# A change to a kernel

A Trainium2 kernel in raw Bass. Each change is traced through the code before it is run; then its result is given, and at the end why.

## The inputs

From the reference program:

~~~python
kernel_name = 'mk_xattn_seq_d4_seqx_r4_3a11d9'
~~~

The reference program's inputs, by name, type and shape:

~~~text
x: float32 [8, 112, 512]
ctx_1024: float32 [8, 375, 256]
pos_1xS: int32 [1, 112]
mask_BxS_ik0: int32 [8, 112]
mask_BxS2_bk0: bool [8, 375]
L0_xattn_ln_in_w: float32 [512]
L0_xattn_ln_post_attn_w: float32 [512]
L0_xattn_ln_post_cross_w: float32 [512]
L0_xattn_v_qkv: float32 [512, 1536]
L0_xattn_l_qkv: float32 [512, 1536]
L0_xattn_v_dense: float32 [512, 512]
L0_xattn_l_dense: float32 [512, 512]
L0_xattn_cq_w: float32 [512, 256]
L0_xattn_ckv_w: float32 [256, 512]
L0_xattn_cdense_w: float32 [256, 512]
L0_xattn_v_gate: float32 [512, 1376]
L0_xattn_v_up: float32 [512, 1376]
L0_xattn_v_down: float32 [1376, 512]
L0_xattn_l_gate: float32 [512, 1376]
L0_xattn_l_up: float32 [512, 1376]
L0_xattn_l_down: float32 [1376, 512]
L1_xattn_ln_q_g: float32 [512]
L1_xattn_ln_q_b: float32 [512]
L1_xattn_Wq: float32 [512, 1024]
L1_xattn_Wkv: float32 [256, 2048]
L1_xattn_Wo: float32 [1024, 512]
L1_xattn_attn_gate: float32 [1]
L1_xattn_ln_ff_g: float32 [512]
L1_xattn_ln_ff_b: float32 [512]
L1_xattn_W1: float32 [512, 2048]
L1_xattn_W2: float32 [2048, 512]
L1_xattn_ff_gate: float32 [1]
L2_xattn_W_mem: float32 [512, 256]
L2_xattn_W_gate: float32 [512, 1024]
L2_xattn_b_gate: float32 [512]
L2_xattn_norm_w: float32 [512]
L3_xattn_ln_q_g: float32 [512]
L3_xattn_ln_q_b: float32 [512]
L3_xattn_Wq: float32 [512, 1024]
L3_xattn_Wkv: float32 [256, 2048]
L3_xattn_Wo: float32 [1024, 512]
L3_xattn_attn_gate: float32 [1]
L3_xattn_ln_ff_g: float32 [512]
L3_xattn_ln_ff_b: float32 [512]
L3_xattn_W1: float32 [512, 2048]
L3_xattn_W2: float32 [2048, 512]
L3_xattn_ff_gate: float32 [1]
~~~

## The kernel

This version passes the check below. Parts that the changes do not touch are left out, as marked.

~~~python
from contextlib import ExitStack
import concourse.bass as bass
from concourse import mybir
F32 = mybir.dt.float32
F32R = mybir.dt.float32r
U8 = mybir.dt.uint8
I32 = mybir.dt.int32
ALU = mybir.AluOpType
ACT = mybir.ActivationFunctionType
AX_X = mybir.AxisListType.X
P = 128
SCRATCH = 1024
B, S, D = 8, 112, 512
T = B * S
HALF = T // 2
BPH = B // 2
KD = D // P
S2, CC, KEYS = 375, 256, 125
KC = CC // P
CH = S2 // KEYS
NH = 16
ITILES = 11
INNER = 1024
FF = 2048
BLOCKS = 8
SLOT = BLOCKS * P
RAW_RING = 3
RING = 4
# ... lines 29 to 35 stand in the diff
          ("Wq3", 4), ("Wo3", 4), ("ff3", 16)]
STORED0 = {}
N_STORED = 0
for _name, _n in STORED:
# ... lines 40 to 59 left out
def per_batch(L):
    out = []
    for b in range(2, B):
# ... lines 63 to 76 left out
USES = [u for u in WORK if u[1] not in ("q1", "q3") + MASKINGS]
# ... lines 78 to 81 left out
RING_USES = [u for u in SPLITS if u[1][:2] not in ("kv", "ct", "q1", "q3")]
# ... lines 83 to 87 left out
C_ID, C_MEAN, C_ROT, C_COS, C_SIN, C_CAUSAL, C_POS, C_EVEN, C_ODD, C_H4, C_H8, C_END = (
# ... lines 89 to 94 left out
class PoolPlan:
    def __init__(self):
        self.n = 0
        self.count = {"act": 0, "dve": 0}
        self.tiles = {}
        self.order = []
    def add(self, key, who):
        self.count[who] += 1
        self.tiles[key] = (self.n, who, self.count[who])
        self.order.append((who, self.count[who]))
# ... lines 105 to 118 stand in the diff
        self.recip = sem(name + "_recip")
        self.scaled = sem(name + "_scaled")
        self.turned = sem(name + "_turned")
        self.probs_out = sem(name + "_probs_out")
        self.summed = sem(name + "_summed")
        self.out = sem(name + "_out")
        self.k_high = sem(name + "_k_high")
        self.mask_in = [sem(f"{name}_mask_in{i}") for i in range(2)]
        self.masked = sem(name + "_masked")
def build(nc, xT, ctxF, ctxK, kmask, tt, ttT, pos, walls, vecs, gates, consts, outT):
    ctx = ExitStack()
    with ctx:
        place = [SCRATCH + 128]
        def at(name, shape, dt, offset):
            return nc.alloc_sbuf_tensor_at(name, shape, dt, offset=offset)
        def sb(name, shape, dt=F32):
            size = 1 if dt == U8 else 4
            for d in shape[1:]:
                size *= d
            offset = place[0]
            place[0] += -(-size // 32) * 32
            return at(name, shape, dt, offset)
        def sem(name):
            return ctx.enter_context(nc.semaphore(name))
        raw = sb("raw", [P, RAW_RING, SLOT])
        wh = sb("wh", [P, RING, SLOT], F32R)
        wl = sb("wl", [P, RING, SLOT], F32R)
# ... lines 146 to 154 left out
        nh_ = sb("nh", [P, KD, T], F32R)
        nl_ = sb("nl", [P, KD, T], F32R)
        ol8 = at("ol8", [P, INNER // P, T], F32R, o_f)
        fused = at("fused", [P, KD, T], F32, o_f)
        o_q = place[0]
        q1 = sb("q1", [P, INNER // P, T])
        qT = at("qT", [P, KD, T], F32, o_q)
        kT = at("kT", [P, KD, T], F32, o_q + 4 * KD * T)
        qch = at("qch", [P, KC, T], F32R, o_q)
        qcl = at("qcl", [P, KC, T], F32R, o_q + 4 * KC * T)
        kv0h = at("kv0h", [P, KC * 2 * CC], F32R, o_q + 8 * KC * T)
        kv0l = at("kv0l", [P, KC * 2 * CC], F32R, o_q + 8 * KC * T + 8 * KC * CC)
        oh8 = at("oh8", [P, INNER // P, T], F32R, o_q)
        hw = at("hw", [P, KC, T], F32, o_q)
        pc = at("pc", [P, KC, T], F32, o_q + 4 * KC * T)
        mc = at("mc", [P, KD, T], F32, o_q + 8 * KC * T)
        o_k = place[0]
        kk = sb("kk", [P, 2, 2, 376], F32R)
        v1 = sb("v1", [P, 2, CH, 2 * P])
        ctxt = at("ctxt", [P, 4, CH * CC], F32, o_k)
        place[0] = max(place[0], o_k + 4 * 4 * CH * CC)
        o_c = place[0]
        ctxh = sb("ctxh", [P, 2, KC, 376], F32R)
        ctxl = sb("ctxl", [P, 2, KC, 376], F32R)
        ctxb = at("ctxb", [P, 2, KC, 376], F32, o_c)
        mask8 = sb("mask8", [S, 2, S2], U8)
        maskf = sb("maskf", [S, 2, S2])
        vm = sb("vm", [P, B, S])
        vml = sb("vml", [P, B, S])
        vmT = sb("vmT", [S, 2, B])
        o_s = place[0]
# ... lines 186 to 197 stand in the diff
        sinT = sb("sinT", [P, S])
        gate_in = sb("gate_in", [P, 4])
        gate_t = sb("gate_t", [P, 4])
        o_p = place[0]
        pick = sb("pick", [P, S])
        onehot = at("onehot", [S, S], F32, o_p)
        nmin = sb("nmin", [S, NPROB])
        rsum = sb("rsum", [S, NPROB])
        rinv = sb("rinv", [S, NPROB])
# ... lines 207 to 217 stand in the diff
        probs = [probs_t[:, i, :] for i in range(NPROB)]
        probsT = [probsT_t[:, i, :] for i in range(NTURN)]
        psum = ctx.enter_context(nc.psum_tensor("psum", [P, 8, 512], F32))
        def pool_bank(n):
# ... lines 222 to 226 left out
        pv_bank = psum[:, 7, :]
        ident = cst[:, C_ID:C_ID + P]
        mean_w = cst[:, C_MEAN:C_MEAN + P]
        rot_w = cst[:, C_ROT:C_ROT + P]
        causal = cst[0:S, C_CAUSAL:C_CAUSAL + S]
# ... lines 232 to 262 left out
        chain = sem("chain")
# ... lines 264 to 267 left out
        sq_used = sem("sq_used")
        summed_up = sem("summed_up")
        std_used = sem("std_used")
        normed = sem("normed")
# ... lines 272 to 280 stand in the diff
        order = [(nn, half) for nn in range(5) for half in range(2)] + [
            (5, 0), (6, 0), (5, 1), (6, 1), (7, 0), (7, 1)]
        turn_of = {key: i for i, key in enumerate(order)}
        ln_turn = {key: i for i, key in enumerate([o for o in order if NORMS[o[0]][0] == "ln"])}
        split_turn = {key: i for i, key in enumerate([o for o in order if o[0] != 5])}
        def norm_done(eng, nn, half, k=KD - 1):
            eng.wait_ge(normed, turn_of[nn, half] * KD + k + 1)
        def tile_done(eng, key):
            _, who, count = plan.tiles[key]
            eng.wait_ge(emptied[who], count)
        def hcols(half):
            return slice(half * HALF, (half + 1) * HALF)
        def bcols(b):
            return slice(b * S, (b + 1) * S)
# ... lines 295 to 301 left out
        def qk_order(hooks):
            seq = []
            for group in range(2):
                for half in range(2):
                    for m in range(4 * group, 4 * group + 4):
# ... lines 307 to 383 left out
        def keys_of(i):
            return kk[:, i % 3] if i % 3 < 2 else kk2
        block = ctx.enter_context(nc.Block())
        @block.tensor
        def _(pe):
# ... lines 389 to 394 left out
            def product(out, pairs):
                for i, (lhsT, rhs) in enumerate(pairs):
                    last = nc.tensor.matmul(out, lhsT, rhs, start=(i == 0), stop=(i == len(pairs) - 1))
                return last
            def product3(out, quads):
                n = len(quads)
                for i, (ah, al, bh, bl) in enumerate(quads):
                    nc.tensor.matmul(out, ah, bh, start=(i == 0), stop=False)
                    nc.tensor.matmul(out, ah, bl, start=False, stop=False)
                    last = nc.tensor.matmul(out, al, bh, start=False, stop=(i == n - 1))
                return last
            def product3_early(out, quads, nn, half):
# ... lines 407 to 411 left out
                for i, (ah, al, bh, bl) in enumerate(quads):
                    norm_done(pe, nn, half, i)
                    last = nc.tensor.matmul(out, ah, bl, start=False, stop=(i == n - 1))
# ... lines 415 to 443 left out
            def stage(name, rhs_of, nblocks, who, mpc, ready=None, nn=None):
# ... lines 445 to 448 left out
                for j, it in enumerate(seq):
# ... lines 450 to 461 left out
                    for e in range(len(who)):
# ... lines 463 to 466 left out
                        if name in PLAIN:
                            last = product(out, [(w[:, blk[i]], rhs_of(half, i)) for i in range(nblocks)])
                        else:
                            quads = [(w[0][:, blk[i]], w[1][:, blk[i]], *rhs_of(half, i)) for i in range(nblocks)]
                            if nn is not None and first and e == 0:
                                last = product3_early(out, quads, nn, half)
                            else:
                                last = product3(out, quads)
                        last.then_inc(tile_ready, 1)
# ... lines 476 to 481 left out
            def mlp(name, nn):
                nt = HIDDEN[name]
                def down(half, i):
# ... lines 485 to 498 left out
                    for m in range(KD):
# ... lines 500 to 503 left out
                        last = nc.tensor.matmul(out, w[1][:, blk], ah, start=False, stop=(i == nt - 1))
                    last.then_inc(acc_step, 1)
# ... lines 506 to 508 left out
                for j, it in enumerate(items):
# ... lines 510 to 514 left out
                    src = [(nh_[:, k, hcols(half)], nl_[:, k, hcols(half)]) for k in range(KD)]
                    for e in range(2 if name == "mlp" else 1):
# ... lines 517 to 519 left out
                        if m == 0 and e == 0:
                            last = product3_early(pool_bank(n)[:, 0:HALF], quads, nn, half)
                        else:
                            last = product3(pool_bank(n)[:, 0:HALF], quads)
                        last.then_inc(tile_ready, 1)
# ... lines 525 to 530 left out
            def project(a, kind, i, part):
# ... lines 532 to 536 left out
                w = [t[:, 0:KC * 2 * width].rearrange("p (k n) -> p k n", k=KC) for t in both_w]
# ... lines 538 to 542 left out
                if kind == "K":
                    cols = slice(g * P, (g + 1) * P)
                    last = product3(pool_bank(n)[:, 0:376], [(w[0][:, k, cols], w[1][:, k, cols], c[0][:, k, :], c[1][:, k, :])
                                                             for k in range(KC)])
                else:
                    cols = slice(width + g * 2 * P, width + (g + 1) * 2 * P)
                    for j in ((0, 1), (2,))[part]:
                        keys = slice(j * KEYS, (j + 1) * KEYS)
                        last = product3(pool_bank(n)[0:KEYS, j % 2 * 2 * P:(j % 2 + 1) * 2 * P],
                                        [(c[0][:, k, keys], c[1][:, k, keys], w[0][:, k, cols], w[1][:, k, cols])
                                         for k in range(KC)])
                last.then_inc(tile_ready, 1)
            def scores(a, s):
                b, h = s // a.nh, s % a.nh
                out = s_bank(s)[:, 0:a.nk]
                if a is att_self:
                    ops = [(qm[:, b % 2, h // 4, h % 4, :], kT[:, h // 4, bcols(b)])]
                elif a is att_c0:
                    q = [qmx[:, b % 2, i, h // 8, h % 8, :] for i in range(2)]
                    k = [kk[:, s // 8 % 2, i, :] for i in range(2)]
                    ops = [(*q, *k)]
# ... lines 564 to 574 stand in the diff
                        pe.wait_ge(laid_out, b + 1)
                    elif a is att_2:
                        pe.wait_ge(ctx2_in[b % 2], 16 * (b // 2 + 1))
                        tile_done(pe, ("mem", 1, 1))
                    elif a is att_c0:
                        pe.wait_ge(laid_out, B + b + 1)
                if a.mask == "keys" and s % 8 == 0:
                    pe.wait_ge(split_l, SPLIT_NO[0, "q" + a.name[-1], s // 8] + 1)
                if a.k_heads and s % a.k_heads == 0:
                    tile_done(pe, (a.name, "K", s // a.k_heads, 0))
                if s >= 2:
                    pe.wait_ge(a.maxed if a.mask else a.exped, s - 1)
                if a is att_c0:
                    product3(s_bank(s)[:, 0:376], ops).then_inc(a.scored, 1)
                elif a.k_heads:
                    product(s_bank(s)[:, 0:376], ops).then_inc(a.scored, 1)
                else:
                    product(out, ops).then_inc(a.scored, 1)
            def turn(a, s):
                g = s // a.group
                pe.wait_ge(a.scaled, s + 1)
                if g >= 2 and s % a.group == 0:
                    pe.wait_ge(a.probs_out, g - 1)
                for c in range(a.chunks):
                    o = (s % a.group + c) * S
# ... lines 600 to 636 stand in the diff
                    begin_tile(("vproj", b, e), ("act", "dve")[e])
                n = plan.n - 1
                h_, l_ = chunk("v", 2 * e + k // 2)
                cols = slice((k % 2) * D, (k % 2) * D + D)
                out = pool_bank(n)[0:S, :]
                high, low = nh_[:, k, bcols(b)], nl_[:, k, bcols(b)]
                nc.tensor.matmul(out, high, h_[:, cols], start=(k == 0), stop=False)
                nc.tensor.matmul(out, high, l_[:, cols], start=False, stop=False)
                last = nc.tensor.matmul(out, low, h_[:, cols], start=False, stop=(k == KD - 1))
                if k == KD - 1:
                    last.then_inc(tile_ready, 1)
                    if b == B - 1:
# ... lines 649 to 655 stand in the diff
                            project(a, *unit)
                        if a is att_self and s % 2 == 0 and s // NH + 1 < B:
# ... lines 658 to 665 stand in the diff
            def rotate(i):
                pe.wait_ge(raw_qk, i + 1)
                n = begin_tile(("rot", i), "dve")
                nc.tensor.matmul(pool_bank(n)[:, 0:HALF], rot_w, scr[:, i % 2, :],
# ... lines 670 to 675 left out
            attention(att_self)
            stage("dense", nhl, KD, ("dve", "dve"), 1,
                  ready=lambda half, m: pe.wait_ge(att_self.out, att_self.steps // 4))
            for unit in projected(att_c0, -1):
                project(att_c0, *unit)
            stage("cq", nhl, KD, ("dve",), 2, nn=1)
            attention(att_c0)
            stage("cdense", nhl, KC, ("dve",), 4, ready=lambda half, m: pe.wait_ge(att_c0.out, att_c0.steps // 8))
            mlp("mlp", 2)
            for L, a, nq, nf in ((1, att_1, 3, 4), (3, att_3, 6, 7)):
                for unit in projected(a, -1):
                    project(a, *unit)
# ... lines 688 to 694 stand in the diff
                          ready=lambda half, m: pe.wait_ge(acc_used, mlp_out("ff1", half) + KD))
                    attention(att_2)
                    stage("memT", lambda half, i: pc[:, i, hcols(half)], KC, ("act",), 4,
                          ready=lambda half, m: pe.wait_ge(att_2.out, B))
                    stage("gate", lambda half, i: (x if i < KD else mc)[:, i % KD, hcols(half)], 8, ("act",), 1,
                          ready=lambda half, m: tile_done(pe, ("memT", 1, KD - 1)))
        @block.scalar
        def _(act):
            given = [0]
            def empty(key):
                n, who, count = plan.tiles[key]
                given[0] += 1
                assert who == "act" and count == given[0]
                act.wait_ge(tile_ready, n + 1)
                return pool_bank(n)
            def norm_part(nn, half, part):
                kind, wname, bname, e = NORMS[nn]
                if part == "s":
                    for k in range(KD):
# ... lines 714 to 716 left out
                        elif k < KD - 1:
                            act.wait_ge(centred, ln_turn[nn, half] * (KD - 1) + k + 1)
                        else:
                            tile_done(act, ("mean", nn, half))
                        if i >= 2:
                            act.wait_ge(sq_used, i - 1)
                        src = norm_src(nn)[:, k, hcols(half)] if kind == "rms" else xc[:, k, :]
                        nc.scalar.activation(sq[:, i % 2, :], src, ACT.Square).then_inc(sq_ready, 1)
# ... lines 725 to 739 left out
            def stage(name, each):
                for it in SEQ[name]:
# ... lines 742 to 747 left out
                    elif each:
                        each(it[1], it[2])
            def context(a, b):
                if a is att_2:
                    act.dma_start(ctxb[:, b % 2, :, 0:S2], ctxF[b]).then_inc(ctx2_in[b % 2], 16)
                elif a.mask == "keys":
# ... lines 754 to 756 left out
            def project(a, kind, i, part):
                if kind == "K":
# ... lines 759 to 761 left out
                    if i >= a.k_slots:
                        act.wait_ge(a.scored, a.k_heads * (i - a.k_slots + 1))
                    if a is att_c0:
                        nc.scalar.copy(kk[:, i % 2, 0, :], bank[:, 0:376]).then_inc(a.k_high, 1)
                    else:
                        for h in range(2):
                            own = slice(64 * h, 64 * h + 64)
                            last = nc.scalar.copy(keys_of(i)[own, h, :], bank[own, 0:376])
                        last.then_inc(a.k_high, 1)
# ... lines 771 to 777 stand in the diff
            def attention(a):
                for s in range(a.steps + LAG):
                    if s < a.steps:
                        act.wait_ge(a.maxed, s + 1)
                        if s >= NPROB:
                            act.wait_ge(a.turned, s - NPROB + 1)
                        src = masked_s[s % 2][:, 0:a.nk] if a.mask else s_bank(s)[:, 0:a.nk]
                        nc.scalar.activation(probs[s % NPROB][:, 0:a.nk], src, ACT.Exp, scale=-1.0,
                                             bias=nmin[:, s % NPROB:s % NPROB + 1],
                                             accum_out=rsum[:, s % NPROB:s % NPROB + 1]).then_inc(a.exped, 1)
                        for unit in projected(a, s):
                            project(a, *unit)
                        if a is att_self and s % 8 == 7 and s // NH + 1 < B:
                            values(s // NH + 1, s % NH // 8)
                        if a.mask == "keys" and s % NH == NH - 1 and s // NH + 2 < B:
                            context(a, s // NH + 2)
                        if a is att_2 and s + 2 < B:
                            context(a, s + 2)
                    t = s - LAG
                    if t >= 0 and t % a.group == a.group - 1:
# ... lines 798 to 808 stand in the diff
            for half in range(2):
                act.dma_start(x[:, :, hcols(half)], xT[:, :, hcols(half)]).then_inc(x_in[half], 16)
            act.dma_start(gate_in[:, :], gates.partition_broadcast(P)).then_inc(gate_in_s, 16)
            act.wait_ge(eps_done, 2)
# ... lines 813 to 817 left out
            def values(b, e):
# ... lines 819 to 821 left out
                if b >= 2:
                    tile_done(act, ("vproj", b - 2, 1))
# ... lines 824 to 826 left out
            attention(att_self)
            stage("dense", None)
            for unit in projected(att_c0, -1):
                project(att_c0, *unit)
# ... lines 831 to 839 left out
            def hidden(name):
                nt = HIDDEN[name]
                def high(g, src):
# ... lines 843 to 846 left out
                    nc.scalar.copy(hid_h[:, g % 2, :], src).then_inc(hid_high, 1)
                def each(half, m):
                    g = hid_no(name, half, m)
                    if name == "mlp" and m >= 1:
                        high(g - 1, scr[:, 2 + (g - 1) % 2, :])
                    bank = empty((name, half, m, 0))
                    if name == "mlp":
# ... lines 854 to 856 left out
                        if m == nt - 1:
                            high(g, scr[:, 2 + g % 2, :])
                    else:
# ... lines 860 to 862 left out
                        tile_done(act, (name, half, m, 0))
                        high(g, scr[:, g % 2, :])
                return each
            stage("mlp", hidden("mlp"))
            for L, a in ((1, att_1), (3, att_3)):
                for unit in projected(a, -1):
                    project(a, *unit)
                def wq(half, m, L=L):
                    bank = empty((f"Wq{L}", half, m))
                    nc.scalar.mul(q1[:, m, hcols(half)], bank[:, 0:HALF], -0.125).then_inc(emptied["act"], 1)
                stage(f"Wq{L}", wq)
                attention(a)
# ... lines 875 to 881 stand in the diff
                stage(f"ff{L}", hidden(f"ff{L}"))
                if L == 1:
                    def memp(half, m):
# ... lines 885 to 887 left out
                    attention(att_2)
                    act.wait_ge(att_1.masked, B)
                    for b in range(2):
                        context(att_3, b)
# ... lines 892 to 905 left out
        def _(dve):
            given = [0]
            links = [0]
            def link(ins):
                links[0] += 1
                ins.then_inc(chain, 1)
                return links[0]
# ... lines 913 to 922 left out
            def norm_part(nn, half, part):
# ... lines 924 to 926 left out
                if part == "a":
                    sum_free(nn, half, "m")
                    x_ready(dve, nn, half, 0)
                    for k in range(1, KD):
                        x_ready(dve, nn, half, k)
                        ins = nc.vector.tensor_add(total[:, :], x[:, 0, cols] if k == 1 else total[:, :], x[:, k, cols])
                        if k < KD - 1:
                            dve.wait_ge(chain, link(ins))
# ... lines 935 to 954 left out
                elif part == "f":
# ... lines 956 to 963 left out
                    for k in range(KD + 1):
                        if k < KD:
                            if kind == "rms":
                                x_ready(dve, nn, half, k)
                            src = x[:, k, cols] if kind == "rms" else xc[:, k, :]
                            nc.vector.scalar_tensor_tensor(xc[:, k, :], src, w[:, k:k + 1], rstd[:, :],
                                                           ALU.mult, ALU.mult).then_inc(nraw, 1)
                        if k >= 1:
                            j = k - 1
                            dve.wait_ge(nhigh, split_turn[nn, half] * KD + j + 1)
                            high = nh_[:, j, cols].bitcast(F32)
                            if kind == "rms":
                                ins = nc.vector.tensor_sub(nl_[:, j, cols], xc[:, j, :], high)
                            else:
                                bias = vec[:, VECS.index(bname), j:j + 1]
                                ins = nc.vector.scalar_tensor_tensor(nl_[:, j, cols], xc[:, j, :], bias, high,
                                                                     ALU.add, ALU.subtract)
                            ins.then_inc(normed, 1)
            def stage(name, each):
                for it in SEQ[name]:
                    if it[0] == "norm":
                        norm_part(*it[1:])
                    elif each and it[0] == "tile":
                        each(it[1], it[2])
            def residual(name, gate=None):
                def each(half, m):
                    bank = empty((name, half, m))
                    xs = x[:, m, hcols(half)]
                    if gate is None:
                        ins = nc.vector.tensor_add(xs, bank[:, 0:HALF], xs)
                    else:
                        ins = nc.vector.scalar_tensor_tensor(xs, bank[:, 0:HALF], gate_t[:, gate:gate + 1], xs,
                                                             ALU.mult, ALU.add)
# ... lines 997 to 1010 stand in the diff
                    dve.wait_ge(chain, link(nc.vector.tensor_scalar(src, pv_bank[:, 0:S], cst[:, C_EVEN:C_EVEN + 1], None,
# ... lines 1012 to 1019 stand in the diff
            def project(a, kind, i, part):
                if kind == "V":
                    return
                bank = empty((a.name, kind, i, part))
                dve.wait_ge(a.k_high, i + 1)
                if a is att_c0:
                    last = nc.vector.tensor_sub(kk[:, i % 2, 1, :], bank[:, 0:376], kk[:, i % 2, 0, :].bitcast(F32))
                else:
                    for h in range(2):
                        own, other = slice(64 * h, 64 * h + 64), slice(64 - 64 * h, 128 - 64 * h)
                        last = nc.vector.tensor_sub(keys_of(i)[other, h, :], bank[own, 0:376],
                                                    keys_of(i)[own, h, :].bitcast(F32))
                last.then_inc(emptied["dve"], 1)
            def values(b, e):
                if not e:
                    return
                bank = empty(("vproj", b, 1))
                tile_done(dve, ("vproj", b, 0))
# ... lines 1038 to 1044 stand in the diff
                        nc.vector.reciprocal(rinv[:, r % NPROB:r % NPROB + 1], rsum[:, r % NPROB:r % NPROB + 1])\
                            .then_inc(a.recip, 1)
                    if s < a.steps:
                        b, h = s // a.nh, s % a.nh
                        col = nmin[:, s % NPROB:s % NPROB + 1]
                        dve.wait_ge(a.scored, s + 1)
                        if a.mask:
                            if a.mask == "keys" and h == 0:
# ... lines 1053 to 1058 left out
                            m = causal if a.mask == "causal" else maskf[:, b % 2, :]
                            nc.vector.tensor_tensor_reduce(out=masked_s[s % 2][:, 0:a.nk], in0=s_bank(s)[:, 0:a.nk],
                                                           in1=m, scale=1.0, scalar=BIG, op0=ALU.add, op1=ALU.min,
                                                           accum_out=col).then_inc(a.maxed, 1)
                        else:
# ... lines 1064 to 1070 stand in the diff
                        values(r // NH + 1, r % NH // 8)
# ... lines 1072 to 1080 stand in the diff
            nc.vector.memset(eps[:, 0:1], 1e-6).then_inc(eps_done, 1)
            nc.vector.memset(eps[:, 1:2], 1e-5).then_inc(eps_done, 1)
            posf = scr[0:S, 1, 0:S]
            wrap = scr[0:S, 2, 128:128 + S]
            dve.wait_ge(pos_in, 16)
            dve.wait_ge(cst_in, 16)
            dve.wait_ge(chain, link(nc.vector.tensor_copy(posf, scr[0:S, 3, 0:S].bitcast(I32))))
            dve.wait_ge(chain, link(nc.vector.tensor_scalar(wrap, posf, 0.0, float(S), ALU.is_lt, ALU.mult)))
            dve.wait_ge(chain, link(nc.vector.tensor_add(posf, posf, wrap)))
            dve.wait_ge(chain, link(nc.vector.tensor_scalar(wrap, posf, 0.0, float(S - 1), ALU.max, ALU.min)))
            nc.vector.tensor_scalar(onehot[:, :], wrap, cst[0:S, C_POS:C_POS + 1], None, ALU.is_equal)\
                .then_inc(onehot_done, 1)
            tti = vself[:, 0:T].bitcast(I32).rearrange("p (b s) -> p b s", b=B)
            one = vself[:, T:2 * T].rearrange("p (b s) -> p b s", b=B)
            dve.wait_ge(tt_in, 16)
            link(nc.vector.tensor_scalar(one, tti, 1.0, None, ALU.is_equal))
            link(nc.vector.memset(vm[:, :, :], 0.0))
            dve.wait_ge(chain, links[0])
            dve.wait_ge(chain, link(nc.vector.tensor_mul(vm[:, :, 0:S - 1], one[:, :, 0:S - 1], one[:, :, 1:S])))
            link(nc.vector.tensor_scalar(vml[:, :, :], vm[:, :, :], -1.0, 1.0, ALU.mult, ALU.add))
            dve.wait_ge(ttT_in, 16)
            ttf = scr[0:S, 2, 0:2 * B]
            tti2 = scr[0:S, 2, 2 * B:4 * B].bitcast(I32)
            dve.wait_ge(chain, link(nc.vector.tensor_scalar(ttf, tti2, 1.0, None, ALU.is_equal)))
            nc.vector.tensor_mul(vmT[:, 0, :], ttf[:, 0:B], ttf[:, B:2 * B]).then_inc(vmT_done, 1)
# ... lines 1106 to 1108 left out
            def part_of(name, half, m, e, scale, out):
# ... lines 1110 to 1112 left out
                dve.wait_ge(chain, n)
                dve.sem_inc(emptied["dve"], 1)
            def rope(i):
# ... lines 1116 to 1130 left out
                dve.wait_ge(chain, links[0])
# ... lines 1132 to 1149 left out
            def dense(half, m):
                xs = x[:, m, hcols(half)]
                for e in range(2):
# ... lines 1153 to 1155 left out
                    if e == 0:
                        dve.wait_ge(chain, link(ins))
# ... lines 1158 to 1171 left out
            def hidden(name, gate=None):
                nt = HIDDEN[name]
                def low(g, src):
                    dve.wait_ge(hid_high, g + 1)
                    nc.vector.tensor_sub(hid_l[:, g % 2, :], src, hid_h[:, g % 2, :].bitcast(F32)).then_inc(hid_low, 1)
                def each(half, m):
                    g = hid_no(name, half, m)
                    if name == "mlp":
# ... lines 1180 to 1183 left out
                        dve.wait_ge(chain, link(nc.vector.tensor_mul(scr[:, g % 2, :], scr[:, g % 2, :], mine)))
# ... lines 1185 to 1196 left out
                    if m == nt - 1:
                        dve.wait_ge(acc_step, g + 1)
                        for k in range(KD):
# ... lines 1200 to 1202 left out
                            else:
                                ins = nc.vector.scalar_tensor_tensor(xs, acc, gate_t[:, gate:gate + 1], xs,
# ... lines 1205 to 1209 left out
            for L, a in ((1, att_1), (3, att_3)):
# ... lines 1211 to 1216 left out
                if L == 1:
# ... lines 1218 to 1220 left out
                    def fuse(half, m):
# ... lines 1222 to 1225 left out
                        dve.wait_ge(chain, link(nc.vector.tensor_mul(t, scr[:, i % 2, :], mc[:, m, cols])))
# ... lines 1227 to 1229 left out
        def _(pool):
            def projected_all(a, b):
                return 1 + max(plan.tiles[a.name, "K", (b + 1) * NH // a.k_heads - 1, 0][0],
                               plan.tiles[a.name, "V", (b + 1) * NH // a.v_heads - 1, 1][0])
            def slot(u):
# ... lines 1235 to 1237 left out
                if name[:3] == "ctx":
# ... lines 1239 to 1241 left out
                    if c < 2 and a is att_3:
                        pool.wait_ge(att_2.scored, B)
                    if c >= 2:
                        pool.wait_ge(tile_ready, projected_all(a, c - 2))
                    src = raw[:, n % RAW_RING, 0:KC * S2].rearrange("p (k n) -> p k n", k=KC)
                    return src, ctxh[:, c % 2, :, 0:S2], ctxl[:, c % 2, :, 0:S2]
                chunk_raw = raw[:, n % RAW_RING, :]
                if name == "kv0":
                    pool.wait_ge(att_self.scored, att_self.steps)
                    return chunk_raw, kv0h[:, :], kv0l[:, :]
                if name[:2] == "kv":
                    if name == "kv1":
                        pool.wait_ge(att_c0.scored, att_c0.steps)
                    else:
                        pool.wait_ge(tile_ready, projected_all(att_1, B - 1))
                    cols = slice(c * SLOT, (c + 1) * SLOT)
# ... lines 1258 to 1262 left out
            steps = [0]
            def split_queries(u):
# ... lines 1265 to 1267 left out
                tile_done(pool, ("W" + name, b // BPH, 7))
                if i == 0:
                    norm_done(pool, {"q1": 3, "q3": 6}[name], 1)
                if i >= 2:
                    pool.wait_ge(ATT[name[-1]].scored, 8 * (i - 1))
                def step(ins):
                    steps[0] += 1
                    ins.then_inc(q_step, 1)
                    pool.wait_ge(q_step, steps[0])
                if n_split >= 1:
                    pool.wait_ge(split_l, n_split)
                for h in range(2):
                    own, other = slice(64 * h, 64 * h + 64), slice(64 - 64 * h, 128 - 64 * h)
                    src = q1[own, 4 * g:4 * g + 4, bcols(b)]
                    step(nc.gpsimd.tensor_scalar(qd[own, i % 2, h], src, 1.0, 1.0, ALU.mult, ALU.mult))
# ... lines 1283 to 1291 stand in the diff
                if name == "mself":
                    pool.wait_ge(rope_done, 8)
                    if b >= 2:
                        pool.wait_ge(att_self.scored, NH * (b - 1))
# ... lines 1296 to 1302 stand in the diff
                    work = [(qmx[:, b % 2, i, :, j, :], t[:, :, bcols(b)].bitcast(F32), C_H8 + j)
                            for j in range(8) for i, t in enumerate((qch, qcl))]
                for dst, src, col in work:
                    last = nc.gpsimd.tensor_scalar(dst, src, cst[:, col:col + 1], None, ALU.mult)
                last.then_inc(laid_out, 1)
            pool.wait_ge(cst_in, 16)
            for u in WORK:
# ... lines 1310 to 1314 left out
                if u[1] in ("q1", "q3"):
# ... lines 1316 to 1318 left out
                src, high, low = slot(u)
                nc.gpsimd.tensor_scalar(high, src, 1.0, 1.0, ALU.mult, ALU.mult).then_inc(split_h, 1)
                pool.wait_ge(split_h, n + 1)
                nc.gpsimd.tensor_tensor(low, src, high.bitcast(F32), ALU.subtract).then_inc(split_l, 1)
        @block.sync
        def _(sp):
            sp.dma_start(scr[0:S, 3, 0:S].bitcast(I32), pos.partition_broadcast(S)).then_inc(pos_in, 16)
            sp.dma_start(cst[:, :], consts).then_inc(cst_in, 16)
            sp.dma_start(vself[:, 0:T].bitcast(I32), tt.partition_broadcast(P)).then_inc(tt_in, 16)
            sp.dma_start(scr[0:S, 2, 2 * B:4 * B].bitcast(I32), ttT).then_inc(ttT_in, 16)
            for n, (use, name, c) in enumerate(USES):
                if n >= RAW_RING:
                    last = USES[n - RAW_RING]
                    if last[1] in PLAIN:
                        sp.wait_ge(*chunk_last[last])
                    else:
                        sp.wait_ge(split_l, SPLIT_NO[last] + 1)
                if name[:3] == "ctx":
                    src = ctxF[c].rearrange("p k n -> p (k n)")
                    sp.dma_start(raw[:, n % RAW_RING, 0:KC * S2], src).then_inc(raw_in[n % RAW_RING], 16)
# ... lines 1339 to 1433 left out
    after = np.concatenate([types[1:], np.zeros_like(types[:1])])
# ... lines 1435 to 1456 left out
~~~

## The check

Each version is built for the chip and then run in the instruction-level simulator with its race detector on. The run must end, and the outputs must be finite and agree with the reference within bounds. A version can fail by a data race, a semaphore race, a deadlock, NaN or inf, wrong values, a read of memory that it has not written, or a refusal by the build. The simulator fills memory that was never written with NaN and refuses most reads of bytes that still belong to an earlier tile. The race detector takes semaphore waits and drains, with what follows from them, as order. Queue order serves between TensorE's matmuls and transposes, except in the row-tile case below; on another engine it does not order a compute instruction's write after an earlier compute instruction's read, whatever the distance. It also counts as data races, when nothing orders them, two engines on one PSUM bank and 32-partition quadrant, reads included; two matmuls from different row tiles of one tiling mode into one bank and quadrant; and two Pool instructions in which different Q7 cores both read or both write the same 16 partitions, the cores being counted from each operand's start partition. A wait on an engine's compute instruction covers its earlier compute instructions. Most reads of SBUF or PSUM bytes last written under another tensor's name are refused, padding included.

## Change 1, to the kernel above

~~~diff
--- before.py
+++ after.py
@@ -29,7 +29,7 @@
 BIG = 3.4028234663852886e38
 LAG = 2
 NPROB = 3
-NTURN = 3
+NTURN = 5
 POOL = 3
 STORED = [("qk", 8), ("v", 4), ("dense", 4), ("kv0", 1), ("cq", 1), ("cdense", 1), ("gu", 22), ("down", 11),
           ("kv1", 4), ("Wq1", 4), ("Wo1", 4), ("kv3", 4), ("ff1", 16), ("mem", 1), ("memT", 1), ("gate", 4),
@@ -105,14 +105,15 @@
         self.n += 1
         return self.n - 1
 class Attention:
-    def __init__(self, name, nh, nk, group, pvgroup, mask, k_heads, v_heads, sem):
-        self.name, self.nh, self.nk, self.group, self.pvgroup, self.mask = name, nh, nk, group, pvgroup, mask
+    def __init__(self, name, nh, nk, group, outgroup, mask, k_heads, v_heads, sem):
+        self.name, self.nh, self.nk, self.group, self.outgroup, self.mask = name, nh, nk, group, outgroup, mask
         self.chunks = 1 if nk <= P else CH
         self.kw = nk // self.chunks
         self.steps = B * nh
         self.k_heads, self.v_heads = k_heads, v_heads
         self.k_slots = 3 if mask == "keys" else 2
-        self.pvlag = LAG + group + 1
+        self.quad = min(4, nh)
+        self.turn_w = max(group, self.chunks) * S
         self.scored = sem(name + "_scored")
         self.maxed = sem(name + "_maxed")
         self.exped = sem(name + "_exped")
@@ -186,12 +187,15 @@
         scr = sb("scr", [P, 4, HALF])
         xc = sb("xc", [P, KD, HALF])
         qd = at("qd", [P, 2, 2, 4, S], F32R, o_s)
-        ql = at("ql", [P, 2, 4, S], F32R, o_s + 4 * 16 * S)
-        kk2 = at("kk2", [P, 2, 376], F32R, o_s + 6 * 16 * S)
+        ql = at("ql", [P, 2, 2, 4, S], F32R, o_s + 4 * 16 * S)
+        o_n = place[0]
         sq = sb("sq", [P, 2, HALF])
         total = sb("total", [P, HALF])
         std = sb("std", [P, HALF])
         rstd = sb("rstd", [P, HALF])
+        probsT_t = at("probsT_t", [P, NTURN, 4 * S], F32, o_n)
+        assert 4 * NTURN * 4 * S <= place[0] - o_n
+        kk2 = sb("kk2", [P, 2, 376], F32R)
         cst = sb("cst", [P, C_END])
         vec = sb("vec", [P, len(VECS), KD])
         cosT = sb("cosT", [P, S])
@@ -207,11 +211,11 @@
         eps = sb("eps", [P, 2])
         o_a = place[0]
         masked_t = sb("masked_t", [S, 2, S2])
-        probs_t = sb("probs_t", [S, NPROB, S2])
-        probsT_t = sb("probsT_t", [P, NTURN, 4 * S])
+        probs_t = sb("probs_t", [S, NPROB, 376])
         hid_h = at("hid_h", [P, 2, HALF], F32R, o_a)
         hid_l = at("hid_l", [P, 2, HALF], F32R, o_a + 8 * HALF)
         vtmp = at("vtmp", [S, 2, D], F32, o_s)
+        print('PLACE', place[0])
         assert place[0] <= 229344, place[0]
         vS = vself[0:S, :].rearrange("p (b d) -> p b d", b=B)
         masked_s = [masked_t[:, i, :] for i in range(2)]
@@ -272,9 +276,9 @@
         centred = sem("centred")
         att_self = Attention("self", NH, S, 4, 4, "causal", 0, 0, sem)
         att_c0 = Attention("cross0", NH, S2, 1, 8, None, 8, 16, sem)
-        att_1 = Attention("cross1", NH, S2, 1, 2, "keys", 2, 4, sem)
+        att_1 = Attention("cross1", NH, S2, 1, 4, "keys", 2, 4, sem)
         att_2 = Attention("memory", 1, S2, 1, 1, None, 0, 0, sem)
-        att_3 = Attention("cross3", NH, S2, 1, 2, "keys", 2, 4, sem)
+        att_3 = Attention("cross3", NH, S2, 1, 4, "keys", 2, 4, sem)
         ATT = {"0": att_c0, "1": att_1, "3": att_3}
         plan = PoolPlan()
         chunk_last = {}
@@ -564,11 +568,9 @@
                 elif a is att_2:
                     ops = [(hw[:, k, bcols(b)], ctxb[:, b % 2, k, 0:S2]) for k in range(KC)]
                 else:
-                    r = slice(64 * (h % 2), 64 * (h % 2) + 64)
-                    both_q, low_q = qd[:, s // 8 % 2, h % 2, h // 2 % 4, :], ql[r, s // 8 % 2, h // 2 % 4, :]
-                    t = keys_of(s // 2)
-                    k = t[:, h % 2, :]
-                    ops = [(both_q, k), (low_q, t[r, h % 2, :])]
+                    high_q, low_q = [t[:, s // 8 % 2, h % 2, h // 2 % 4, :] for t in (qd, ql)]
+                    k = keys_of(s // 2)[:, h % 2, :]
+                    ops = [(high_q, k), (low_q, k)]
                 if h == 0:
                     if a is att_self:
                         pe.wait_ge(rope_done, 16)
@@ -600,37 +602,47 @@
                     last = nc.tensor.transpose(t_bank(g)[0:a.kw, o:o + S],
                                                probs[s % NPROB][:, c * a.kw:(c + 1) * a.kw], ident[0:S, 0:S])
                 last.then_inc(a.turned, 1)
-            def weigh(a, s):
-                b, h = s // a.nh, s % a.nh
-                g = s // a.group
-                pe.wait_ge(a.probs_out, g + 1)
-                if a is att_self and h == 0:
+            def weigh(a, u):
+                s0 = u * a.quad
+                b, h0 = s0 // a.nh, s0 % a.nh
+                p = s0 // a.outgroup
+                pe.wait_ge(a.probs_out, (u + 1) * a.quad // a.group)
+                if a is att_self and h0 == 0:
                     tile_done(pe, ("vproj", b, 1))
-                if a.v_heads and s % a.v_heads == 0:
-                    tile_done(pe, (a.name, "V", s // a.v_heads, 1))
-                if s % a.pvgroup == 0 and s >= a.pvgroup:
-                    pe.wait_ge(a.out, s // a.pvgroup)
-                pT = probsT[g % NTURN]
-                if a is att_self:
-                    last = nc.tensor.matmul(pv_bank[32 * (h % 4):32 * (h % 4) + 32, 0:S], vS[:, b, 32 * h:32 * h + 32],
-                                            pT[0:S, (h % 4) * S:(h % 4 + 1) * S], start=True, stop=True)
-                elif a is att_c0:
-                    j = h // 2
-                    o = 32 * (j % 4)
-                    for c in range(CH):
-                        last = nc.tensor.matmul(pv_bank[o:o + 32, h % 2 * S:(h % 2 + 1) * S], v1[0:KEYS, b % 2, c, 32 * j:32 * j + 32],
-                                                pT[0:KEYS, c * S:(c + 1) * S], start=(c == 0), stop=(c == CH - 1))
-                elif a is att_2:
+                if a.v_heads and s0 % a.v_heads == 0:
+                    tile_done(pe, (a.name, "V", s0 // a.v_heads, 1))
+                if s0 % a.outgroup == 0 and p >= 1:
+                    pe.wait_ge(a.out, p)
+                if a is att_2:
                     pe.wait_ge(ctxt_in[b % 4], 16 * (b // 4 + 1))
+                    pT = probsT[s0 % NTURN]
                     for e in range(KC):
                         last = product(pv_bank[:, e * S:(e + 1) * S],
                                        [(ctxt[0:KEYS, b % 4, c * CC + e * P:c * CC + (e + 1) * P], pT[0:KEYS, c * S:(c + 1) * S])
                                         for c in range(CH)])
-                else:
-                    o, ov = 64 * (h % 2), 64 * (h % 4)
+                    last.then_inc(a.summed, 1)
+                    return
+                if a is att_self:
+                    pT = probsT[u % NTURN]
+                    for j in range(4):
+                        h = h0 + j
+                        last = nc.tensor.matmul(pv_bank[32 * j:32 * j + 32, 0:S], vS[:, b, 32 * h:32 * h + 32],
+                                                pT[0:S, j * S:(j + 1) * S], start=True, stop=True)
+                    last.then_inc(a.summed, 1)
+                    return
+                for pair in ((0, 2), (1, 3)) if a is att_c0 else ((0, 1), (2, 3)):
                     for c in range(CH):
-                        last = nc.tensor.matmul(pv_bank[o:o + 64, 0:S], v1[0:KEYS, s // 4 % 2, c, ov:ov + 64],
-                                                pT[0:KEYS, c * S:(c + 1) * S], start=(c == 0), stop=(c == CH - 1))
+                        for i in pair:
+                            h = h0 + i
+                            pT = probsT[(s0 + i) % NTURN][0:KEYS, c * S:(c + 1) * S]
+                            if a is att_c0:
+                                o, w, ov, col = 32 * (h // 2 % 4), 32, 32 * (h // 2), h % 2
+                            else:
+                                o, w, ov, col = 64 * (h % 2), 64, 64 * (h % 4), h // 2 % 2
+                            slot = s0 // a.v_heads % 2
+                            last = nc.tensor.matmul(pv_bank[o:o + w, col * S:(col + 1) * S],
+                                                    v1[0:KEYS, slot, c, ov:ov + w], pT,
+                                                    start=(c == 0), stop=(c == CH - 1))
                 last.then_inc(a.summed, 1)
             def values(b, e, k):
                 if k == 0:
@@ -649,7 +661,7 @@
                         for c in (2 * e, 2 * e + 1):
                             chunk_last[(0, "v", c)] = (tile_ready, plan.n)
             def attention(a):
-                for s in range(a.steps + a.pvlag):
+                for s in range(a.steps + LAG + 2):
                     if s < a.steps:
                         scores(a, s)
                         for unit in projected(a, s):
@@ -658,8 +670,9 @@
                             values(s // NH + 1, s % NH // 8, s % 8 // 2)
                     if 0 <= s - LAG < a.steps:
                         turn(a, s - LAG)
-                    if s >= a.pvlag:
-                        weigh(a, s - a.pvlag)
+                    w = s - LAG - 1
+                    if 0 <= w < a.steps and w % a.quad == a.quad - 1:
+                        weigh(a, w // a.quad)
             pe.wait_ge(cst_in, 16)
             def nhl(half, i):
                 return nh_[:, i, hcols(half)], nl_[:, i, hcols(half)]
@@ -688,7 +701,7 @@
                 stage(f"Wq{L}", nhl, KD, ("act",), 2, nn=nq)
                 attention(a)
                 stage(f"Wo{L}", lambda half, i: (oh8[:, i, hcols(half)], ol8[:, i, hcols(half)]), 8, ("dve",), 1,
-                      ready=lambda half, m, a=a: pe.wait_ge(a.out, a.steps // 2))
+                      ready=lambda half, m, a=a: pe.wait_ge(a.out, a.steps // a.outgroup))
                 mlp(f"ff{L}", nf)
                 if L == 1:
                     stage("mem", lambda half, i: x[:, i, hcols(half)], KD, ("act",), 2,
@@ -771,7 +784,7 @@
                     return
                 bank = empty((a.name, kind, i, part))
                 if i >= 2:
-                    act.wait_ge(a.summed, a.v_heads * (i - 1))
+                    act.wait_ge(a.summed, a.v_heads * (i - 1) // a.quad)
                 w = (2, 1)[part] * 2 * P
                 dst = v1[0:KEYS, i % 2, 2 * part:2 * part + (2, 1)[part], :]
                 nc.scalar.copy(dst.rearrange("p c n -> p (c n)"), bank[0:KEYS, 0:w]).then_inc(emptied["act"], 1)
@@ -798,11 +811,12 @@
                         g = t // a.group
                         act.wait_ge(a.turned, t + 1)
                         if g >= NTURN:
-                            act.wait_ge(a.summed, (g - NTURN + 1) * a.group)
+                            act.wait_ge(a.summed, (g - NTURN) * a.group // a.quad + 1)
                         w = max(a.group, a.chunks) * S
                         nc.scalar.copy(probsT[g % NTURN][0:a.kw, 0:w], t_bank(g)[0:a.kw, 0:w]).then_inc(a.probs_out, 1)
-                        if a is att_2 and NTURN <= g and g - NTURN + 4 < B:
-                            key_major(g - NTURN + 4)
+                        if a is att_2 and 3 <= g < B - 1:
+                            act.wait_ge(a.summed, g - 2)
+                            key_major(g + 1)
             def key_major(b):
                 act.dma_start(ctxt[0:KEYS, b % 4, :], ctxK[b]).then_inc(ctxt_in[b % 4], 16)
             act.dma_start(vec[:, :, :], vecs).then_inc(vec_in, 16)
@@ -875,7 +889,7 @@
                 if L == 1:
                     for b in range(2):
                         context(att_2, b)
-                    act.wait_ge(att_1.summed, att_1.steps)
+                    act.wait_ge(att_1.summed, att_1.steps // att_1.quad)
                     for b in range(4):
                         key_major(b)
                 stage(f"Wo{L}", None)
@@ -997,14 +1011,20 @@
                     ins.then_inc(emptied["dve"], 1)
                 return each
             def out_group(a, p):
-                dve.wait_ge(a.summed, (p + 1) * a.pvgroup)
-                s = p * a.pvgroup
+                dve.wait_ge(a.summed, (p + 1) * a.outgroup // a.quad)
+                s = p * a.outgroup
                 b, h = s // a.nh, s % a.nh
                 if a is att_2:
                     nc.vector.tensor_copy(pc[:, :, bcols(b)], pv_bank[:, 0:KC * S].rearrange("p (e s) -> p e s", e=KC))\
                         .then_inc(a.out, 1)
                     return
-                t = h // a.pvgroup
+                if a.mask == "keys":
+                    src = pv_bank[:, 0:2 * S].rearrange("p (t s) -> p t s", t=2)
+                    high = oh8[:, h // 2:h // 2 + 2, bcols(b)]
+                    dve.wait_ge(chain, link(nc.vector.tensor_copy(high, src)))
+                    nc.vector.tensor_sub(ol8[:, h // 2:h // 2 + 2, bcols(b)], src, high.bitcast(F32)).then_inc(a.out, 1)
+                    return
+                t = h // a.outgroup
                 src = pv_bank[:, 0:S]
                 if a is att_c0:
                     src = pick[:, :]
@@ -1012,8 +1032,7 @@
                                                                     ALU.mult)))
                     dve.wait_ge(chain, link(nc.vector.scalar_tensor_tensor(src, pv_bank[:, S:2 * S], cst[:, C_ODD:C_ODD + 1],
                                                                            src, ALU.mult, ALU.add)))
-                high = (nh_ if a in (att_self, att_c0) else oh8)[:, t, bcols(b)]
-                low = (nl_ if a in (att_self, att_c0) else ol8)[:, t, bcols(b)]
+                high, low = nh_[:, t, bcols(b)], nl_[:, t, bcols(b)]
                 n = link(nc.vector.tensor_copy(high, src))
                 dve.wait_ge(chain, n)
                 nc.vector.tensor_sub(low, src, high.bitcast(F32)).then_inc(a.out, 1)
@@ -1038,7 +1057,10 @@
                 nc.vector.scalar_tensor_tensor(vS[:, b, :], bank[0:S, :], vmT[:, 1, b:b + 1], vtmp[:, b % 2, :],
                                                ALU.mult, ALU.add).then_inc(emptied["dve"], 1)
             def attention(a):
-                for s in range(a.steps + a.pvlag):
+                if a.nk == S2:
+                    dve.wait_ge(chain, link(nc.vector.memset(probs_t[:, :, S2:S2 + 1], 0.0)))
+                wide = a.nk + a.nk % 2
+                for s in range(a.steps + LAG + 2):
                     r = s - 1
                     if 0 <= r < a.steps:
                         dve.wait_ge(a.exped, r + 1)
@@ -1064,7 +1086,7 @@
                             nc.vector.tensor_reduce(col, s_bank(s)[:, 0:a.nk], AX_X, ALU.min).then_inc(a.maxed, 1)
                     if 0 <= r < a.steps:
                         dve.wait_ge(a.recip, r + 1)
-                        pr = probs[r % NPROB][:, 0:a.nk]
+                        pr = probs[r % NPROB][:, 0:wide]
                         nc.vector.tensor_scalar(pr, pr, rinv[:, r % NPROB:r % NPROB + 1], None, ALU.mult)\
                             .then_inc(a.scaled, 1)
                     if a is att_self and 0 <= r < a.steps and r % 8 == 7 and r // NH + 1 < B:
@@ -1072,9 +1094,9 @@
                     if 0 <= r < a.steps:
                         for unit in projected(a, r):
                             project(a, *unit)
-                    w = s - a.pvlag
-                    if w >= 0 and w % a.pvgroup == a.pvgroup - 1:
-                        out_group(a, w // a.pvgroup)
+                    w = s - LAG - 2
+                    if 0 <= w < a.steps and w % a.outgroup == a.outgroup - 1:
+                        out_group(a, w // a.outgroup)
             for t in (ctxh, ctxl):
                 for b in range(2):
                     nc.vector.memset(t[:, b, :, S2:S2 + 1].bitcast(F32), 0.0).then_inc(pad_done, 1)
@@ -1283,9 +1305,10 @@
                     step(nc.gpsimd.tensor_scalar(qd[other, i % 2, h], src, 1.0, 1.0, ALU.mult, ALU.mult))
                 nc.gpsimd.sem_inc(split_h, 1)
                 for h in range(2):
-                    own = slice(64 * h, 64 * h + 64)
-                    step(nc.gpsimd.tensor_tensor(ql[own, i % 2], q1[own, 4 * g:4 * g + 4, bcols(b)],
-                                                 qd[own, i % 2, h].bitcast(F32), ALU.subtract))
+                    own, other = slice(64 * h, 64 * h + 64), slice(64 - 64 * h, 128 - 64 * h)
+                    src, high = q1[own, 4 * g:4 * g + 4, bcols(b)], qd[own, i % 2, h].bitcast(F32)
+                    step(nc.gpsimd.tensor_tensor(ql[own, i % 2, h], src, high, ALU.subtract))
+                    step(nc.gpsimd.tensor_tensor(ql[other, i % 2, h], src, high, ALU.subtract))
                 nc.gpsimd.sem_inc(split_l, 1)
             def lay_out(u):
                 _, name, b = u
@@ -1296,7 +1319,7 @@
                     work = [(qm[:, b % 2, :, j, :], qT[:, :, bcols(b)], C_H4 + j) for j in range(4)]
                 else:
                     if b == 0:
-                        pool.wait_ge(att_self.summed, att_self.steps)
+                        pool.wait_ge(att_self.summed, att_self.steps // att_self.quad)
                     tile_done(pool, ("cq", b // BPH, 1))
                     if b >= 2:
                         pool.wait_ge(att_c0.scored, NH * (b - 1))
~~~

### Trace

1. Hunks in order.
- NTURN goes from 3 to 5. `pvgroup` is renamed `outgroup`. `quad`, `turn_w` appear and `pvlag` goes.
- `ql` gains an axis, `kk2` becomes its own tensor, and `probsT_t` lies over sq/total/std/rstd.
- `probs_t` rows become 376 wide, and a print is added.
- att_1 and att_3 get outgroup 4.
- `scores` reads `ql` over 128 partitions.
- `weigh` works by four heads, with interleaved pairs on `pv_bank`; `summed` now counts units.
- The PE loop bound and the Wo, V-projection, probsT, key_major, ctxt and lay_out waits are rescaled.
- DVE `out_group` gets a "keys" path. A pad memset and wide scaling are added.
- Pool writes `ql` on both halves.

2. Space. HALF is 448. `scr` and `xc` take 7168 bytes each, so `o_n` is o_s+14336. `qd` takes 2·2·4·112·4 = 7168, and `ql` the same from o_s+7168, ending at o_n. sq 3584 plus three times 1792 is 8960; `4 * NTURN * 4 * S` is 8960, so the assert holds. The total falls by 5376 for the old probsT and grows by 3008 for kk2. hid_h and hid_l need 7168 bytes from `o_a`; masked (3008) plus probs (4512) give 7520, so they stay covered.

3. Can ACT write probsT while a norm still uses those bytes? Before an attention, every part of the split norm ends in DVE's `rstd` read, which increments `nraw`, and in `normed`. The first probsT copy waits `a.turned`, which follows scores, which follow products on the normed data. sq, total and std are consumed before rstd exists. In the other direction, dense, cdense, Wo and memT wait for the full count of `a.out`, so x changes, and the next norm starts, only after every `summed`. DVE waits `summed` itself in `out_group`. Each user writes its own name before reading. The printed lines order this overlay.

4. `ql` over xc: Pool waits `norm_done(pool, {"q1": 3, "q3": 6}[name], 1)`, whose last increments come after the last xc reads. Slot i%2 is reused after `scored` reaches 8(i-1), so the heads of i-2 are finished.

5. Pool operands. `ql[other]` takes two inputs, both from `own`, so their start partitions agree. Each instruction goes through `step`, which waits `q_step`; no two Pool instructions overlap here, whichever cores write. All 128 partitions of both h are written before `split_l`, which PE awaits.
The product is now high_q·(kh+kl) + low_q·(kh+kl), adding only the small low·low term. Both matmuls use all rows, so no 64-row tile remains in that bank.

6. `weigh`, accumulation groups. For att_c0 with h0=0, pair (0,2) gives o=0 and 32, column 0; pair (1,3) gives the same o, column 1. For h0=4, o is 64 and 96. For keys, pair (0,1) gives o=0 and 64, then (2,3) column 1. Could one group's start clear the other's bits? The Trainium skill's PSUM page says a start clears bits over the bank times the quadrants written; each pair's quadrants are disjoint. The second pair's start clears only bits of finished groups and leaves their data. These are column tiles over one full row tile (K=125 or 112), so the row-tile collision rule is not met.

7. Indices. `v1` slot: s0//16%2 = b%2 for c0, s0//4%2 for keys. ov = 32·(h//2) reaches 224, plus 32 is 256. pT is (s0+i)%5. Each copy writes 336 columns of 125 partitions, exactly what is read; att_self writes 448 of 112.

8. Counts, keys attention. u=0 runs at PE s=6 and waits probs_out ≥ 4. ACT gives the fourth at t=3, its s=5; exp(5) wants turned 3, done at PE s=4. ACT at t=5 waits summed ≥ (0)//4+1 = 1; PE s=6 needs only turn(4) before. At t=9 it waits 2, supplied at PE s=10. u=1 there waits out ≥ 1; DVE reaches w=3 at its s=7. Middle u=10: PE s=46 waits out ≥ 10, DVE gave it at s=43. Last, u=31: w=127 at PE s=130, inside the bound 132; DVE w=127 at s=131. Every wait looks back, so no cycle closes.

9. att_self: u=0 waits probs_out ≥ 1, from t=3. Slot reuse at g=5 waits summed ≥ 1. att_c0: `out_group(0)` waits 8//4 = 2 and u=2 at s=14 waits out ≥ 1, given at DVE s=11. att_2: quad 1, weigh(1) at PE s=4 waits out 1, which DVE gives at s=4 after scored 5, already issued at PE s=4.

10. V evacuation: `a.v_heads * (i - 1) // a.quad` is 4(i-1) or i-1, exactly the units of slot i-2. For keys, the unit is weighed at PE s=4(i-2)+6, one trip earlier than the old last head, so the wait is met no later than before. The unit start waits `tile_done` of V.

11. key_major: g=3..6 loads b=4..7 into slot (g+1)%4, last used by b=g-3; `summed ≥ g-2` covers that unit. ACT at g=3 needs weigh(0), at PE s=3. The loads before the loop wait 32 = 128//4, the final count. lay_out also waits 32.

12. `out_group` for keys: h is a multiple of 4, columns 0 and 1 hold tiles h//2 and h//2+1, matching `oh8[:, h//2:h//2+2]`. Each op has one PSUM input. oh8 lies over q1, but the scores of these heads waited `split_l`, after Pool's q1 reads for that group. The chain wait orders copy and subtraction; the next weigh waits `out`.

13. Pad column. DVE zeroes `probs_t[:, :, 375]` and waits chain before the loop. It lies over hid in slots 0 and 1, but DVE has waited `acc_step` for the last down matmul. In the loop the in-place scaling rewrites the zero; its next reader three heads later waits `recip`, a later DVE instruction, covering that write. ACT writes 0:375 and PE reads 3·125, so neither touches the pad.

14. The left-out lines might still name `pvgroup` or an old `summed` count; they are not printed and nothing shown points there.

15. Weighing: no fault has been found. The riskiest new access is probsT over the norm buffers, closed by `pe.wait_ge(a.out, a.steps // a.outgroup)` and its counterparts afterwards, and by `normed` before. The forecast is that the version passes, with the residual risk in unseen lines.

Verdict before the run: it passes the check (chance of passing: 80 in 100).

### Result

The version passed the check.

## Why change 1 passed

A near version failed with a data race:

~~~text
PsumBankConflict: PSUM bank conflict (core 0): DVE READ(psum) and the earlier PE WRITE(psum) both use PSUM bank 7, partitions 0-31, and nothing orders them: the earlier instruction is PE instruction #7439 and engine DVE is only synchronized with PE instructions through #7430.
Prior Instruction I-10015 :  PE Matmult out=[dt.float32@psum_set+3920:[[4096, 128], [1, 112]]] in=[dt.float32@probsT_t_92_set+672:[[2240, 125], [1, 112]], dt.float32@ctxt_75_set+1408:[[3072, 125], [1, 128]]] start_tensor_calc=False stop_tensor_calc=True tile_size=(128, 128) tile_position=(0, 0)  update:S[memory_summed]++1
[cut]
~~~

From that version to this one (the hunks that bear on the fault; 3 others are left out):

~~~diff
--- before.py
+++ after.py
@@ -612,12 +612,11 @@
                 if a.v_heads and s0 % a.v_heads == 0:
                     tile_done(pe, (a.name, "V", s0 // a.v_heads, 1))
-                if s0 % a.outgroup == 0 and p >= 2:
-                    pe.wait_ge(a.out, p - 1)
-                o_pv = p % 2 * 2 * S
+                if s0 % a.outgroup == 0 and p >= 1:
+                    pe.wait_ge(a.out, p)
                 if a is att_2:
                     pe.wait_ge(ctxt_in[b % 4], 16 * (b // 4 + 1))
                     pT = probsT[s0 % NTURN]
                     for e in range(KC):
-                        last = product(pv_bank[:, o_pv + e * S:o_pv + (e + 1) * S],
+                        last = product(pv_bank[:, e * S:(e + 1) * S],
                                        [(ctxt[0:KEYS, b % 4, c * CC + e * P:c * CC + (e + 1) * P], pT[0:KEYS, c * S:(c + 1) * S])
                                         for c in range(CH)])
@@ -1016,11 +1015,10 @@
                 s = p * a.outgroup
                 b, h = s // a.nh, s % a.nh
-                o = p % 2 * 2 * S
                 if a is att_2:
-                    nc.vector.tensor_copy(pc[:, :, bcols(b)], pv_bank[:, o:o + KC * S].rearrange("p (e s) -> p e s", e=KC))\
+                    nc.vector.tensor_copy(pc[:, :, bcols(b)], pv_bank[:, 0:KC * S].rearrange("p (e s) -> p e s", e=KC))\
                         .then_inc(a.out, 1)
                     return
                 if a.mask == "keys":
-                    src = pv_bank[:, o:o + 2 * S].rearrange("p (t s) -> p t s", t=2)
+                    src = pv_bank[:, 0:2 * S].rearrange("p (t s) -> p t s", t=2)
                     high = oh8[:, h // 2:h // 2 + 2, bcols(b)]
                     dve.wait_ge(chain, link(nc.vector.tensor_copy(high, src)))
~~~

The place most easily broken is `pv_bank`. Every unit lands in this one bank: PE fills it in `weigh` and DVE empties it in `out_group`.

Two lines keep them apart. `dve.wait_ge(a.summed, (p + 1) * a.outgroup // a.quad)` holds the read until the group is complete. `if s0 % a.outgroup == 0 and p >= 1: pe.wait_ge(a.out, p)` holds the next group's first matmul until the previous read has finished.

The near version alternated halves with `o_pv = p % 2 * 2 * S` and waited only `a.out, p - 1` from p = 2. Its Matmult writes offset 3920 = 7·512 + 224 + 112: the odd half, e = 1. It raises `memory_summed`, so it belongs to att_2.

The message does not name the DVE instruction; likely it is `out_group`'s `tensor_copy` of the preceding unit from the even half. The gap from #7430 to #7439 fits three transposes plus six matmuls after the scores DVE had waited for.

The columns are disjoint, but the rule, from the message and the Trainium skill's PSUM page, counts bank and quadrant, reads included. Here `out` orders the pair.

On a chip. No chip run of this version is shown, and a pass in the simulator leaves that open.

The trace in hindsight. The forecast was right. Steps 8, 9 and 12 decided it: `u=1 there waits out ≥ 1` with DVE's read at its s=7, att_2's `weigh(1) at PE s=4 waits out 1`, and `the next weigh waits out`. In att_2 that is the order the near version lost. Step 15 ranked the probsT overlay as the riskiest access; the near run points to `pv_bank` instead, which the trace had also closed. Step 14 rested on left-out lines; the pass settles that doubt for the check, and the overlay and pad column doubts of steps 3 and 13 too.

To carry over. When a PSUM accumulator is split into alternating column ranges of one bank and the reuse wait is relaxed by one group, check that the writing and reading engines stay ordered per bank and 32-partition quadrant; disjoint columns do not separate them.
